# A change to a kernel

A Trainium2 kernel in raw Bass. Each change is traced through the code before it is run; then its result is given, and at the end why.

## The inputs

From the reference program:

~~~python
kernel_name = 'mk_flamingo_gated_d4_seqx_r4_a23e6f'
~~~

The reference program's inputs, by name, type and shape:

~~~text
x: float32 [8, 256, 256]
ctx_1024: float32 [8, 256, 256]
mask_BxS2_bf1: bool [8, 256]
g_xattn: float32 [4]
g_ffn: float32 [4]
L0_ffn_w_gate: float32 [704, 256]
L0_ffn_w_up: float32 [704, 256]
L0_ffn_w_down: float32 [256, 704]
L1_xattn_Wq: float32 [256, 1024]
L1_xattn_Wk: float32 [256, 1024]
L1_xattn_Wv: float32 [256, 1024]
L1_xattn_Wo: float32 [1024, 256]
L1_xattn_bo: float32 [256]
L1_ffn_gate_W: float32 [8, 256]
L1_ffn_w1_e: float32 [8, 256, 1024]
L1_ffn_w3_e: float32 [8, 256, 1024]
L1_ffn_w2_e: float32 [8, 1024, 256]
L1_ffn_w1_s: float32 [8, 256, 128]
L1_ffn_w3_s: float32 [8, 256, 128]
L1_ffn_w2_s: float32 [8, 128, 256]
L2_xattn_W_out: float32 [256, 256]
L2_xattn_b_out: float32 [256]
L2_ffn_w_gate: float32 [768, 256]
L2_ffn_w_up: float32 [768, 256]
L2_ffn_w_down: float32 [256, 768]
L3_ffn_w_gate: float32 [1024, 256]
L3_ffn_w_up: float32 [1024, 256]
L3_ffn_w_down: float32 [256, 1024]
~~~

## The kernel

This version passes the check below. Parts that the changes do not touch are left out, as marked.

~~~python
from contextlib import ExitStack
import concourse.bass as bass
from concourse import mybir
P = 128
F32 = mybir.dt.float32
F32R = mybir.dt.float32r
BF16 = mybir.dt.bfloat16
U32 = mybir.dt.uint32
I32 = mybir.dt.int32
U8 = mybir.dt.uint8
ALU = mybir.AluOpType
ACT = mybir.ActivationFunctionType
AX = mybir.AxisListType
B, S, D = 8, 256, 256
TILES = B * S // P
KD = D // P
# ... lines 17 to 20 left out
class Chain:
    def __init__(self, sem, per):
        self.sem, self.per = sem, per
    def turn(self, eng, n):
        self.eng, self.n, self.j = eng, n, 0
        return self
    def link(self, ins):
        ins.then_inc(self.sem, 1)
        self.j += 1
        assert self.j <= self.per
        self.eng.wait_ge(self.sem, self.n * self.per + self.j)
# ... lines 32 to 34 left out
    def sb(self, name, shape, dt=F32):
        return self.ctx.enter_context(self.nc.sbuf_tensor(name, shape, dt))
    def sem(self, name):
        return self.ctx.enter_context(self.nc.semaphore(name))
# ... lines 39 to 57 left out
    def sb(self, name, shape, dt=F32):
        return self.ctx.enter_context(self.nc.sbuf_tensor(f"{self.name}_{name}", shape, dt))
    def ps(self, name, shape, dt=F32):
        return self.ctx.enter_context(self.nc.psum_tensor(f"{self.name}_{name}", shape, dt))
    def sem(self, name):
        self.sems.append(self.nc.alloc_semaphore(f"{self.name}_{name}"))
        return self.sems[-1]
# ... lines 65 to 80 left out
    def turn(u, par):
        for lag, step in steps:
            if not isinstance(u, int) or 0 <= u - lag < n:
                step(u - lag, (par - lag) % 2)
    first = most + 2 + most % 2
# ... lines 86 to 100 left out
        self.core, self.nc = core, core.nc
# ... lines 102 to 108 left out
        self.done = st.sem("ln_done")
    def vector_stats(self, dve, t, par, x_done=None):
# ... lines 111 to 135 left out
def later(t):
    return not isinstance(t, int) or t >= 2
def transpose_weights(nc, pe, act, parts, ps, ident, ready, filled, copied):
    for g, (blocks, out) in enumerate(parts):
# ... lines 140 to 152 left out
        self.ps = [st.ps(f"{name}{k}", [P, 512]) for k in range(n)]
# ... lines 154 to 157 left out
        self.banks, self.eng = banks, eng
        self.base, self.count, self.pos = [0] * banks.n, [0] * banks.n, 0
# ... lines 160 to 165 left out
        for _ in range(uses):
# ... lines 167 to 173 left out
        use = self.use()
# ... lines 175 to 185 left out
        before = [b + c for b, c in zip(self.base, self.count)]
        self.base, self.count, self.pos = [i * e + b for e, b in zip(each, before)], [0] * self.banks.n, 0
# ... lines 188 to 193 left out
        st = Stage(nc, ctx, "load")
        norm = Norm(core, st)
        x_in, const_a, g_in = [st.sem(f"x_in{h}") for h in range(4)], st.sem("const_a"), st.sem("g_in")
        tanh_done = st.sem("tanh_done")
        graw = st.sb("graw", [P, 8])
        block = ctx.enter_context(nc.Block())
        @block.sync
        def _(sp):
            for h in range(4):
                q = TILES // 4
                sp.dma_start(core.x[:, h * q:(h + 1) * q, :],
                             ins["x"].rearrange("b (h p) d -> p (b h) d", p=P)[:, h * q:(h + 1) * q, :]
                             ).then_inc(x_in[h], 16)
        @block.scalar
        def _(act):
            act.dma_start(graw[:, 0:4], ins["g_xattn"].partition_broadcast(P)).then_inc(g_in, 16)
            act.dma_start(graw[:, 4:8], ins["g_ffn"].partition_broadcast(P)).then_inc(g_in, 16)
            act.wait_ge(g_in, 32)
            nc.scalar.activation(core.tg[:, :], graw[:, :], ACT.Tanh).then_inc(tanh_done, 1)
            act.wait_ge(tanh_done, 1)
        @block.gpsimd
        def _(pool):
            nc.gpsimd.memset(core.minus_half[:, :], -0.5).then_inc(const_a, 1)
            nc.gpsimd.memset(core.eps[:, :], LN_EPS)
            nc.gpsimd.memset(core.ident[:, :], 0.0).then_inc(const_a, 1)
            pool.wait_ge(const_a, 2)
            nc.gpsimd.affine_select(out=core.ident[:, :], in_=core.ident[:, :], compare_op=ALU.not_equal, fill=1.0,
                                    base=0, pattern=[[-1, P]], channel_multiplier=1).then_inc(const_a, 1)
            norm.gpsimd_all(pool)
# ... lines 223 to 250 left out
        st = Stage(nc, ctx, "fa")
# ... lines 252 to 268 left out
        block = ctx.enter_context(nc.Block())
# ... lines 270 to 272 left out
        def _(sp):
            load_batches(sp, core, ins, xs, xs_in, lambda e, n: e.wait_ge(scores, n),
                         cs, cs_in, lambda e, n: e.wait_ge(scores, n))
# ... lines 276 to 326 left out
        def _(pool):
            norm.gpsimd_all(pool)
# ... lines 329 to 360 left out
    def __init__(self, nc, st, name, width, bufs=2):
# ... lines 362 to 375 left out
        def blocks(ap):
            return ap.rearrange("p (b k) -> p b k", k=self.BLOCK)
# ... lines 378 to 393 left out
    def gpsimd(self, pool, n, par, dst, dst_free=None):
# ... lines 395 to 406 left out
def stage_fp4_ffn(nc, core, ins):
    tg = core.tg[:, 4:5]
    FF = ins["L0_ffn_w_gate"].shape[0]
# ... lines 410 to 422 left out
            ps = st.ps("ps", [P, 2, 4 * P])
# ... lines 424 to 438 left out
            def _(sp):
                for w, name in enumerate(("L0_ffn_w_gate", "L0_ffn_w_up")):
                    sp.dma_start(nat[:, w, 0:FT - 1, :], ins[name][0:FULL, :].rearrange("(r p) k -> p r k", p=P)
                                 ).then_inc(w_in[w], 16)
                    sp.dma_start(nat[0:FF - FULL, w, FT - 1, :], ins[name][FULL:FF, :]).then_inc(w_in[w], 16)
                sp.dma_start(natd[:, :, 0:FF], ins["L0_ffn_w_down"].rearrange("(r p) k -> p r k", p=P)
                             ).then_inc(w_in[2], 16)
# ... lines 446 to 456 left out
            def _(pool):
                nc.gpsimd.memset(nat[FF - FULL:P, :, FT - 1, :], 0.0).then_inc(padded, 1)
                pool.wait_ge(padded, 1)
                nc.gpsimd.memset(natdq[:, :, FF:FP], 0.0).then_inc(padded, 1)
                for w in range(2):
                    quant.gpsimd(pool, w, w, natq[:, w, :, :].rearrange("p r k -> p (r k)"))
                for r in range(2):
                    quantd.gpsimd(pool, r, r, natdq[:, r, 0:FF])
            @block.tensor
            def _(pe):
                pe.wait_ge(padded, 2)
                transpose_weights(nc, pe, None, parts, ps, core.ident[:, :], ready, filled, copied)
            @block.scalar
            def _(act):
                transpose_weights(nc, None, act, parts, ps, core.ident[:, :], ready, filled, copied)
# ... lines 472 to 587 left out
def stage_cross_attention(nc, core, ins):
    HEADS, DH = 16, 64
    INNER = HEADS * DH
    PAIRS = HEADS // 2
    GROUP = 4
# ... lines 593 to 597 left out
        st = Stage(nc, ctx, "ca")
# ... lines 599 to 625 left out
        block = ctx.enter_context(nc.Block())
# ... lines 627 to 863 left out
        def _(pool):
            nc.gpsimd.memset(qT[:, :, :, :], 0.0).then_inc(const, 1)
            pool.wait_ge(bias_ready, 1)
            with pool.Fori(0, TILES) as t:
                nc.gpsimd.tensor_tensor(core.x[:, t, :], core.x[:, t, :], bias[:, :], ALU.add).then_inc(bias_added, 1)
            norm.gpsimd_all(pool)
# ... lines 870 to 880 left out
        keep = Stage(nc, outer, "moe")
# ... lines 882 to 899 left out
            both = st.sb("both", [P, TILES, E], BF16)
            before = st.sb("before", [P, P], BF16)
# ... lines 902 to 1066 left out
def moe_experts(nc, core, ins, x_list, y_list, table, slot):
# ... lines 1068 to 1071 left out
    with ExitStack() as ctx:
        st = Stage(nc, ctx, "me")
# ... lines 1074 to 1086 left out
        y_ps, y_ready, y_out = st.sem("y_ps"), st.sem("y_ready"), st.sem("y_out")
        scattered = st.sem("scattered")
        block = ctx.enter_context(nc.Block())
        LAST = TILES * 3 + E
# ... lines 1091 to 1189 left out
            def store_y(t, turns):
                act.wait_ge(y_ready, turns)
                act.dma_start(y_tiles[:, t, :], y[:, :]).then_inc(y_out, 16)
# ... lines 1193 to 1224 left out
        def _(pool):
            for t in range(TILES):
                for j in range(slot.shape[2]):
                    nc.gpsimd.indirect_dma_start(
                        out=x_list, out_offset=bass.IndirectOffsetOnAxis(ap=slot[:, t, j:j + 1], axis=0),
                        in_=core.xn[:, t, :], in_offset=None).then_inc(scattered, 16)
            pool.wait_ge(scattered, 16 * slot.shape[1] * slot.shape[2])
# ... lines 1232 to 1234 left out
        st = Stage(nc, ctx, "mc")
# ... lines 1236 to 1240 left out
        block = ctx.enter_context(nc.Block())
        @block.sync
        def _(sp):
            sp.dma_start(shared[:, :, :], y_list[0:TILES * P, :].rearrange("(t p) d -> p t d", p=P)
                         ).then_inc(shared_in, 16)
# ... lines 1246 to 1277 left out
def stage_local_attention(nc, core, ins):
    HEADS, W = 16, 64
    DH = D // HEADS
    PAIRS = HEADS // 2
    PK = PAIRS // KD
    UNITS = S // W
# ... lines 1284 to 1286 left out
    with ExitStack() as ctx:
        st = Stage(nc, ctx, "la")
# ... lines 1289 to 1293 left out
        own = st.sb("own", [P, 8])
# ... lines 1295 to 1313 left out
        block = ctx.enter_context(nc.Block())
# ... lines 1315 to 1345 left out
        PER = (2 * UNITS, 2 * UNITS, UNITS, 4)
# ... lines 1347 to 1373 left out
        def _(pe):
# ... lines 1375 to 1409 left out
            def turn(b, par, nb):
# ... lines 1411 to 1449 left out
        def _(act):
# ... lines 1451 to 1472 left out
            def turn(b, par, nb):
# ... lines 1474 to 1538 left out
        def _(pool):
# ... lines 1540 to 1545 left out
            nc.gpsimd.affine_select(out=own[:, :], in_=own[:, :], compare_op=ALU.is_ge, fill=0.0, base=0,
                                    pattern=[[-DH, 8]], channel_multiplier=1).then_inc(const, 1)
            pool.wait_ge(const, 6)
            nc.gpsimd.affine_select(out=own[:, :], in_=own[:, :], compare_op=ALU.is_ge, fill=0.0, base=DH - 1,
                                    pattern=[[DH, 8]], channel_multiplier=-1).then_inc(const, 1)
            for h in range(2):
                pool.wait_ge(const, 7 + h)
                half = masks[h * W:(h + 1) * W, :, :, :]
                nc.gpsimd.affine_select(out=half, in_=half, compare_op=ALU.is_ge, fill=NEG, base=W,
                                        pattern=[[0, 2], [0, 4], [-1, P]], channel_multiplier=1).then_inc(const, 1)
# ... lines 1556 to 1564 left out
            def spread(b, par, nb):
# ... lines 1566 to 1589 left out
def stage_int_ffn(nc, core, ins):
    FF = ins["L2_ffn_w_gate"].shape[0]
# ... lines 1592 to 1594 left out
    with ExitStack() as outer:
        keep = Stage(nc, outer, "if")
# ... lines 1597 to 1601 left out
        with ExitStack() as ctx:
# ... lines 1603 to 1609 left out
            ps = st.ps("ps", [P, 2, 512])
# ... lines 1611 to 1626 left out
            def _(sp):
                for w, name in enumerate(("L2_ffn_w_gate", "L2_ffn_w_up", "L2_ffn_w_down")):
                    cols = ins[name].shape[1]
                    sp.dma_start(nat[w].rearrange("p (r k) -> p r k", k=cols),
                                 ins[name].rearrange("(r p) k -> p r k", p=P)).then_inc(w_in[w], 16)
            @block.vector
            def _(dve):
# ... lines 1634 to 1637 left out
                for w in range(3):
                    def blocks(ap):
                        return ap.rearrange("p (b k) -> p b k", k=BLOCK)
# ... lines 1641 to 1656 left out
            def _(pool):
                pool.wait_ge(x_max, 1)
                nc.gpsimd.partition_all_reduce(xall[:, :], xmax[:, :], P, bass.bass_isa.ReduceOp.max
                                               ).then_inc(x_all, 1)
            @block.tensor
            def _(pe):
                transpose_weights(nc, pe, None, parts, ps, core.ident[:, :], ready, filled, copied)
            @block.scalar
            def _(act):
                transpose_weights(nc, None, act, parts, ps, core.ident[:, :], ready, filled, copied)
# ... lines 1667 to 1669 left out
def int_gate_up(nc, core, wT, scal, gate, up):
    FF = gate.shape[2]
    HALF = FF // 2
    with ExitStack() as ctx:
        st = Stage(nc, ctx, "ig")
# ... lines 1675 to 1677 left out
        reach = st.sb("reach", [P, 2])
        ps_x = st.ps("ps_x", [P, 512])
        ps = [st.ps(f"ps{j}", [P, 512]) for j in range(4)]
# ... lines 1681 to 1683 left out
        maxed, merged, reached, ends = st.sem("maxed"), st.sem("merged"), st.sem("reached"), Chain(st.sem("ends"), 12)
        block = ctx.enter_context(nc.Block())
# ... lines 1686 to 1709 left out
        def _(act):
# ... lines 1711 to 1716 left out
            def keep(t, par):
# ... lines 1718 to 1725 left out
        def _(dve):
# ... lines 1727 to 1736 left out
            def maxima(t, par):
# ... lines 1738 to 1742 left out
                nc.vector.tensor_tensor(all_max[:, :], all_max[:, :], tile_max[:, par, :], ALU.max
                                        ).then_inc(merged, 1)
                dve.wait_ge(merged, t + 1)
# ... lines 1746 to 1754 left out
        def _(pool):
            pool.wait_ge(ends.sem, 1)
            nc.gpsimd.partition_all_reduce(reach[:, :], most[:, :], P, bass.bass_isa.ReduceOp.max).then_inc(reached, 1)
def int_gating(nc, core, scal, magic, gate, up):
    FF = gate.shape[2]
    SIG = 65536.0
    for phase in range(2):
        with ExitStack() as ctx:
            st = Stage(nc, ctx, f"ip{phase}")
            a, b, c, d, gi = (st.sb(n, [P, 2, FF]) for n in ("a", "b", "c", "d", "gi"))
            tile_max, all_max, reach = st.sb("tile_max", [P, 2]), st.sb("all_max", [P, 1]), st.sb("reach", [P, 1])
# ... lines 1766 to 1768 left out
            product, maxed, merged, reached = (st.sem(n) for n in ("product", "maxed", "merged", "reached"))
            ends = Chain(st.sem("ends"), 12)
# ... lines 1771 to 1773 left out
            def _(act):
                nc.scalar.preload_act_table(ACT.Sigmoid)
                def first(t, par):
# ... lines 1777 to 1794 left out
            def _(dve):
                nc.vector.memset(all_max[:, :], 0.0).then_inc(cleared, 1)
                dve.wait_ge(cleared, 1)
                def integers(t, par):
# ... lines 1799 to 1802 left out
                    if later(t):
                        dve.wait_ge(product, t - 1)
# ... lines 1805 to 1810 left out
                def sigmoid(t, par):
                    dve.wait_ge(sm_ready, t + 1)
                    if later(t):
                        dve.wait_ge(product, t - 1)
                    nc.vector.tensor_scalar(d[:, par, :], c[:, par, :], MAGIC, SIG - 1.0, ALU.subtract, ALU.min
                                            ).then_inc(si_ready, 1)
                def maxima(t, par):
                    dve.wait_ge(product, t + 1)
# ... lines 1819 to 1822 left out
                    nc.vector.tensor_tensor(all_max[:, :], all_max[:, :], tile_max[:, par:par + 1], ALU.max
                                            ).then_inc(merged, 1)
                    dve.wait_ge(merged, t + 1)
# ... lines 1826 to 1845 left out
            def _(pool):
                def body(t, par):
# ... lines 1848 to 1853 left out
                    nc.gpsimd.tensor_tensor(gate[:, t, :], gi[:, par, :], other, ALU.mult).then_inc(product, 1)
# ... lines 1855 to 1858 left out
def int_down(nc, core, tg, wdT, scal, magic, gate):
    FF = gate.shape[2]
    FT = FF // P
    with ExitStack() as ctx:
        st = Stage(nc, ctx, "id")
# ... lines 1864 to 1870 left out
        block = ctx.enter_context(nc.Block())
        @block.scalar
        def _(act):
# ... lines 1874 to 1878 left out
            def back(t, par):
                for c in range(2):
                    act.wait_ge(h_ps, 2 * t + c + 1)
                    if later(t):
                        act.wait_ge(out_ps, t - 1)
                    nc.scalar.activation(hT[:, par, 3 * c:3 * c + 3, :].rearrange("p k n -> p (k n)"),
                                         ps_h[c][:, 0:3 * P], ACT.Copy).then_inc(hT_ready, 1)
            schedule(act, TILES, ((0, front), (2, back)))
        @block.tensor
        def _(pe):
            def front(t, par):
                pe.wait_ge(h_ready, t + 1)
                if not isinstance(t, int) or t >= 1:
                    pe.wait_ge(hT_ready, 2 * t)
                for c in range(2):
                    for j in range(3):
                        f = 3 * c + j
                        last = nc.tensor.transpose(ps_h[c][:, j * P:(j + 1) * P], h[:, par, f * P:(f + 1) * P],
                                                   core.ident[:, :])
                    last.then_inc(h_ps, 1)
            def back(t, par):
                if later(t):
# ... lines 1901 to 1910 left out
        def _(dve):
            def front(t, par):
                dve.wait_ge(a_ready, t + 1)
                if later(t):
# ... lines 1915 to 1919 left out
                residual(nc, dve, core, scal[:, 16:17], ps_o[par][:, 0:D], t, x_done)
                norm.vector_stats(dve, t, par, x_done)
            schedule(dve, TILES, ((1, front), (3, back), (4, lambda t, par: norm.vector_apply(dve, t, par))))
        @block.gpsimd
# ... lines 1924 to 1947 stand in the diff
        xT, cT = st.sb("xT", [P, 2, KD, S]), st.sb("cT", [P, 2, KD, D])
        gs = st.sb("gs", [P, 2, 2, S])
        ps_x, ps_c, ps_p, ps_g = (st.ps(n, [P, 2, 2, S]) for n in ("ps_x", "ps_c", "ps_p", "ps_g"))
# ... lines 1951 to 1972 stand in the diff
                pe.wait_ge(xs_in[par], 16 * (b // 2 + 1))
                pe.wait_ge(cs_in[par], 16 * (b // 2 + 1))
                if later(b):
                    pe.wait_ge(xT_ready, b - 1)
                    pe.wait_ge(cT_ready, b - 1)
                for src, ps in ((xs, ps_x), (cs, ps_c)):
                    for kt in range(KD):
                        for h in range(2):
                            last = nc.tensor.transpose(ps[:, par, kt, h * P:(h + 1) * P],
                                                       src[:, par, h, kt * P:(kt + 1) * P], core.ident[:, :])
                last.then_inc(turned, 1)
            def back(b, par):
                pe.wait_ge(xT_ready, b + 1)
                pe.wait_ge(cT_ready, b + 1)
                if later(b):
# ... lines 1988 to 1994 left out
                last.then_inc(products, 1)
            pipeline(pe, B, front, back)
        @block.scalar
        def _(act):
            def front(b, par):
                act.wait_ge(turned, b + 1)
                if later(b):
                    act.wait_ge(products, b - 1)
                nc.scalar.activation(xT[:, par, :, :], ps_x[:, par, :, :], ACT.Copy).then_inc(xT_ready, 1)
            def back(b, par):
                act.wait_ge(products, b + 1)
                if later(b):
                    act.wait_ge(g_out[par], 16 * (b // 2))
                nc.scalar.activation(gs[:, par, :, :], ps_g[:, par, :, :], ACT.Copy, scale=LR).then_inc(gs_ready, 1)
            def store(b, par):
                act.wait_ge(gs_ready, b + 1)
                act.dma_start(gd[bass.ds(b, 1), 0:S * S].rearrange("o (h p t) -> p (o h) t", p=P, t=S),
                              gs[:, par, :, :]).then_inc(g_out[par], 16)
# ... lines 2013 to 2017 left out
        def _(dve):
            def front(b, par):
                dve.wait_ge(turned, b + 1)
                if later(b):
                    dve.wait_ge(products, b - 1)
                nc.vector.tensor_copy(cT[:, par, :, :], ps_c[:, par, :, :]).then_inc(cT_ready, 1)
            def back(b, par):
                dve.wait_ge(products, b + 1)
# ... lines 2026 to 2238 stand in the diff
        st = Stage(nc, ctx, "so")
        norm = Norm(core, st)
        ps = [st.ps(f"ps{j}", [P, 512]) for j in range(4)]
        y_ps, x_done = st.sem("y_ps"), st.sem("x_done")
        block = ctx.enter_context(nc.Block())
        @block.tensor
        def _(pe):
            for t in range(TILES):
                b, half = divmod(t, 2)
                if t >= 4:
                    pe.wait_ge(x_done, t - 3)
                for h in range(KD):
                    last = nc.tensor.transpose(ps[t % 4][:, h * P:(h + 1) * P],
                                               y_all[:, h, b, half * P:(half + 1) * P], core.ident[:, :])
                last.then_inc(y_ps, 1)
        @block.vector
        def _(dve):
# ... lines 2256 to 2262 left out
            with dve.Fori(0, TILES // 4 - 1) as i:
# ... lines 2264 to 2271 left out
        def _(pool):
            norm.gpsimd_all(pool)
def stage_bit_ffn(nc, core, ins):
    FF = ins["L3_ffn_w_gate"].shape[0]
# ... lines 2276 to 2278 left out
    with ExitStack() as outer:
        keep = Stage(nc, outer, "bf")
        wT = keep.sb("wT", [P, 2, KD, FF], BF16)
# ... lines 2282 to 2288 left out
        with ExitStack() as ctx:
# ... lines 2290 to 2292 left out
            part, total = st.sb("part", [P, 3]), st.sb("total", [P, 3])
            inv = st.sb("inv", [P, 3])
            ps = st.ps("ps", [P, 2, 2 * 512], BF16)
            w_in = [st.sem(f"w_in{w}") for w in range(3)]
            steps = Chain(st.sem("steps"), 40)
# ... lines 2298 to 2311 left out
            def _(sp):
                for w, name in enumerate(("L3_ffn_w_gate", "L3_ffn_w_up", "L3_ffn_w_down")):
                    cols = ins[name].shape[1]
                    sp.dma_start(nat[w][:, :].rearrange("p (r k) -> p r k", k=cols),
                                 ins[name].rearrange("(r p) k -> p r k", p=P)).then_inc(w_in[w], 16)
            @block.vector
            def _(dve):
# ... lines 2319 to 2321 left out
                nc.vector.tensor_copy(ident16[:, :], core.ident[:, :]).then_inc(ones_ready, 1)
# ... lines 2323 to 2342 left out
            def _(pool):
                pool.wait_ge(summed, 3)
                nc.gpsimd.partition_all_reduce(total[:, :], part[:, :], P, bass.bass_isa.ReduceOp.add
                                               ).then_inc(reduced, 1)
            @block.tensor
            def _(pe):
                pe.wait_ge(ones_ready, 3)
                transpose_weights(nc, pe, None, parts, ps, ident16[:, :], ready, filled, copied)
            @block.scalar
            def _(act):
                act.wait_ge(ones_ready, 3)
                for w in range(3):
                    act.wait_ge(clipped, w + 1)
                    nc.scalar.activation(tern[w][:, :], nat[w][:, :], ACT.Identity, bias=magic[:, 1:2]
                                         ).then_inc(tern_ready, 1)
                transpose_weights(nc, None, act, parts, ps, ident16[:, :], ready, filled, copied)
        bit_tiles(nc, core, wT, wdT, ident16, magic, xr, xs, wscale, c_up, c_out)
def bit_tiles(nc, core, wT, wdT, ident16, magic, xr, xs, wscale, c_up, c_out):
    FF = wT.shape[3]
# ... lines 2362 to 2364 left out
    with ExitStack() as ctx:
        st = Stage(nc, ctx, "bt")
# ... lines 2367 to 2369 left out
        hi = st.sb("hi", [P, 2, FF], BF16)
# ... lines 2371 to 2385 left out
        block = ctx.enter_context(nc.Block())
# ... lines 2387 to 2417 left out
        def _(pool):
            def body(t, par):
# ... lines 2420 to 2429 left out
        def _(dve):
# ... lines 2431 to 2436 left out
            def product(t, par):
# ... lines 2438 to 2463 left out
            def add(t, par):
# ... lines 2465 to 2505 left out
def build(nc, ins, out, stages=99):
    with ExitStack() as ctx:
        core = Core(nc, ctx)
        core.x = core.sb("x_res", [P, TILES, D])
        core.xn = core.sb("x_norm", [P, TILES, D])
        core.ident = core.sb("ident", [P, P])
        core.minus_half = core.sb("minus_half", [P, 1])
        core.eps = core.sb("eps", [P, 1])
        core.carrier = core.sb("carrier", [P, CARRIERS])
        core.tg = core.sb("tanh_g", [P, 8])
# ... lines 2516 to 2520 left out
        st = Stage(nc, ctx, "store")
        stored = st.sem("stored")
        block = ctx.enter_context(nc.Block())
        @block.sync
        def _(sp):
            sp.dma_start(out.rearrange("b (h p) d -> p (b h) d", p=P), core.x[:, :, :]).then_inc(stored, 16)
            sp.wait_ge(stored, 16)
# ... lines 2528 to 2548 left out
~~~

## The check

Each version is built for the chip and then run in the instruction-level simulator with its race detector on. The run must end, and the outputs must be finite and agree with the reference within bounds. A version can fail by a data race, a semaphore race, a deadlock, NaN or inf, wrong values, a read of memory that it has not written, or a refusal by the build. The simulator fills memory that was never written with NaN and refuses most reads of bytes that still belong to an earlier tile.

## Change 1, to the kernel above

~~~diff
--- before.py
+++ after.py
@@ -1924,24 +1924,23 @@
         def _(pool):
             norm.gpsimd_all(pool)
 def stage_scan(nc, core, ins):
-    TB = 16
-    NBLK = S // TB
+    TB, TG = 16, 4
+    NBLK, NG = S // TB, S // TG
     LR = 1.0 / D
-    GROUP = TB * B
-    assert GROUP == P
-    ROW = TB * S + TB
-    gd = nc.dram_tensor("scan_g", [B, NBLK * ROW], F32, kind="Internal").ap()
-    gdiag = nc.dram_tensor("scan_g_diag", [NBLK, B, TB, TB], F32, kind="Internal").ap()
+    ROW = TG * S + TG
+    PAIRS = NBLK * (NBLK + 1) // 2
+    gd = nc.dram_tensor("scan_g", [B, NG * ROW], F32, kind="Internal").ap()
+    band = nc.dram_tensor("scan_g_band", [NG, B, TG, 2 * TG], F32, kind="Internal").ap()
     with ExitStack() as outer:
         keep = Stage(nc, outer, "sc")
         p0 = keep.sb("p0", [P, KD, B, S])
-        gp = keep.sb("gp", [P, NBLK, S])
+        gm = keep.sb("gm", [P, PAIRS, B, TB])
         y_all = keep.sb("y_all", [P, KD, B, S])
-        scan_products(nc, core, ins, gd, gdiag, p0, gp, LR, TB)
-        scan_steps(nc, core, gdiag, p0, gp, y_all, LR, TB)
+        scan_products(nc, core, ins, gd, band, p0, gm, LR, TG)
+        scan_steps(nc, core, gd, band, p0, gm, y_all, LR, TB, TG)
         scan_output(nc, core, y_all)
-def scan_products(nc, core, ins, gd, gdiag, p0, gp, LR, TB):
-    NBLK = S // TB
+def scan_products(nc, core, ins, gd, band, p0, gm, LR, TG):
+    NG = S // TG
     with ExitStack() as ctx:
         st = Stage(nc, ctx, "sp")
         xs, cs = st.sb("xs", [P, 2, 2, D]), st.sb("cs", [P, 2, 2, D])
@@ -1951,22 +1950,22 @@
         xs_in, cs_in, g_out = [[st.sem(f"{n}{j}") for j in range(2)] for n in ("xs_in", "cs_in", "g_out")]
         turned, xT_ready, cT_ready, products, p0_ready, gs_ready = (st.sem(n) for n in (
             "turned", "xT_ready", "cT_ready", "products", "p0_ready", "gs_ready"))
-        diag_out, gp_in = st.sem("diag_out"), st.sem("gp_in")
+        band_out, gm_clear = st.sem("band_out"), st.sem("gm_clear")
         block = ctx.enter_context(nc.Block())
         @block.sync
         def _(sp):
             load_batches(sp, core, ins, xs, xs_in, lambda e, n: e.wait_ge(turned, n),
                          cs, cs_in, lambda e, n: e.wait_ge(turned, n))
-            for par in range(2):
-                sp.wait_ge(g_out[par], 16 * B // 2)
             for b in range(B):
-                rows = gd[b, :].rearrange("(k r) -> k r", k=NBLK)[:, 0:TB * S].rearrange("k (s t) -> k s t", t=S)
-                sp.dma_start(gdiag[:, b, :, :], rows[:, :, 0:TB]).then_inc(diag_out, 16)
-            for b in range(B):
-                sp.dma_start(gp[b * TB:(b + 1) * TB, :, :],
-                             gd[b, 0:S * S].rearrange("(k s t) -> s k t", s=TB, t=S)).then_inc(gp_in, 16)
-            sp.wait_ge(diag_out, 16 * B)
-            sp.wait_ge(gp_in, 16 * B)
+                sp.wait_ge(g_out[b % 2], 16 * (b // 2 + 1))
+                rows = gd[b, :].rearrange("(n r) -> n r", n=NG)[:, 0:TG * S].rearrange("n (i t) -> n i t", t=S)
+                sp.dma_start(band[0:NG - 1, b, :, :], rows[0:NG - 1, :, 0:2 * TG]).then_inc(band_out, 16)
+                sp.dma_start(band[NG - 1, b, :, 0:TG], rows[NG - 1, :, 0:TG]).then_inc(band_out, 16)
+            sp.wait_ge(band_out, 2 * 16 * B)
+        @block.gpsimd
+        def _(pool):
+            nc.gpsimd.memset(gm[:, :, :, :], 0.0).then_inc(gm_clear, 1)
+            pool.wait_ge(gm_clear, 1)
         @block.tensor
         def _(pe):
             def front(b, par):
@@ -2026,213 +2025,213 @@
                 nc.vector.tensor_scalar(p0[:, :, bass.ds(b, 1), :].rearrange("p h o t -> p (h o) t"),
                                         ps_p[:, par, :, :], 1.0, None, ALU.mult).then_inc(p0_ready, 1)
             pipeline(dve, B, front, back)
-def scan_steps(nc, core, gdiag, p0, gp, y_all, LR, TB):
-    NBLK = S // TB
-    EARLY = TB - 4
+def scan_steps(nc, core, gd, band, p0, gm, y_all, LR, TB, TG):
+    NBLK, NG = S // TB, S // TG
+    PER = TB // TG
     C = KD * B
+    SENT = NG - 2
+    SPLIT = (0, 1, 2)
     with ExitStack() as ctx:
         st = Stage(nc, ctx, "ss")
-        g = st.sb("g", [P, 2, B, TB, TB])
-        mask = st.sb("mask", [P, B])
-        gm = st.sb("gm", [P, 2, NBLK, B, TB])
-        v = st.sb("v", [P, C, TB])
-        y = st.sb("y", [P, 2, C, TB])
-        nq = st.sb("nq", [P, C, TB])
-        part = st.sb("part", [P, 2, C])
-        adds = st.sb("adds", [P, 2, C, TB])
-        left = st.sb("left", [P, C, TB])
-        a = st.sb("a", [P, C, TB + 1])
-        ra = st.sb("ra", [P, C, TB])
-        z = st.sb("z", [P, C, TB])
+        gb = st.sb("gb", [P, 2, PER, B, TG, 2 * TG])
+        v = st.sb("v", [P, C, S])
+        nq = st.sb("nq", [P, 2, C])
+        adds = st.sb("adds", [P, 2, C, 2 * TG])
+        left = st.sb("left", [P, 2, C, 2 * TG])
+        far = st.sb("far", [P, C, TG])
+        az = st.sb("az", [P, 2, C, 1 + TG])
+        ra = st.sb("ra", [P, C])
+        z = st.sb("z", [P, 2, KD, TG, B])
         zT = st.sb("zT", [P, NBLK, KD, P])
-        ps_z = [st.ps(f"ps_z{h}", [P, 512]) for h in range(KD)]
+        ps_z = [st.ps(f"ps_z{j}", [P, 512]) for j in range(2)]
         acc = [st.ps(f"acc{j}", [P, KD, 512]) for j in range(2)]
-        mask_steps = Chain(st.sem("mask_steps"), 3)
-        g_in = [st.sem(f"g_in{j}") for j in range(2)]
-        gm_ready, acc_ready, z_ps, zT_ready, z_early, z_ready = (st.sem(n) for n in (
-            "gm_ready", "acc_ready", "z_ps", "zT_ready", "z_early", "z_ready"))
-        v_ready, v_all, y_ready, y_stored = (st.sem(n) for n in ("v_ready", "v_all", "y_ready", "y_stored"))
-        adds_ready, ra_ready = st.sem("adds_ready"), st.sem("ra_ready")
+        gb_in = [st.sem(f"gb_in{j}") for j in range(2)]
+        gm_in = [st.sem(f"gm_in{n}") for n in range(NBLK)]
+        v_ready, y_ready, yz_ready, z_ready = (st.sem(n) for n in ("v_ready", "y_ready", "yz_ready", "z_ready"))
+        z_ps, zT_ready, acc_ready, merged = (st.sem(n) for n in ("z_ps", "zT_ready", "acc_ready", "merged"))
         own = st.sem("own")
-        OWN = 4 * (TB - 1) + 2 + 2 * (TB - 2) + 2
         block = ctx.enter_context(nc.Block())
-        def blocks(eng, body):
-            body(0, 0)
-            body(1, 1)
-            with eng.Fori(0, NBLK // 2 - 2) as i:
-                body(2 * i + 2, 0)
-                body(2 * i + 3, 1)
-            body(NBLK - 2, 0)
-            body(NBLK - 1, 1)
-        def is_last(k):
-            return isinstance(k, int) and k == NBLK - 1
         def by_batch(ap):
             return ap.rearrange("p (h b) -> p h b", b=B) if len(ap.shape) == 2 else ap.rearrange(
                 "p (h b) t -> p h b t", b=B)
+        def pair(n, k):
+            return n * (n + 1) // 2 + k
         @block.sync
         def _(sp):
-            def body(k, par):
-                if later(k):
-                    sp.wait_ge(v_ready, TB * (k - 1))
-                sp.dma_start(g[:, par, :, :, :].rearrange("p b s t -> p (b s t)"),
-                             gdiag.rearrange("k b s t -> k (b s t)")[bass.ds(k, 1), :].rearrange("o n -> (o n)")
-                             .partition_broadcast(P)).then_inc(g_in[par], 16)
-            blocks(sp, body)
+            def load_band(k):
+                groups = band.rearrange("n b i c -> n (b i c)")
+                full = PER if k < NBLK - 1 else PER - 1
+                sp.dma_start(gb[:, k % 2, 0:full, :, :, :].rearrange("p g b i c -> p (g b i c)"),
+                             groups[PER * k:PER * k + full, :].rearrange("n r -> (n r)").partition_broadcast(P)
+                             ).then_inc(gb_in[k % 2], 16)
+                if full < PER:
+                    sp.dma_start(gb[:, k % 2, full, :, :, 0:TG],
+                                 band[NG - 1, :, :, 0:TG].partition_broadcast(P)).then_inc(gb_in[k % 2], 16)
+            def load_gm(n):
+                for b in range(B):
+                    rows = gd[b, 0:S * S].rearrange("(k s t) -> s k t", s=TB, t=S)
+                    sp.dma_start(gm[b:P:B, pair(n, 0):pair(n, n) + 1, b, :],
+                                 rows[:, 0:n + 1, TB * n:TB * (n + 1)]).then_inc(gm_in[n], 16)
+            load_band(0)
+            load_gm(0)
+            load_band(1)
+            load_gm(1)
+            for k in range(2, NBLK):
+                load_gm(k)
+                sp.wait_ge(v_ready, TB * (k - 1) + 1)
+                load_band(k)
         @block.scalar
         def _(act):
             nc.scalar.preload_act_table(ACT.Sigmoid)
-            def body(k, par):
-                if later(k):
-                    act.wait_ge(y_stored, k - 1)
-                for j in range(TB):
-                    act.wait_ge(v_ready, TB * k + j + 1)
-                    nc.scalar.activation(y[:, par, :, j], v[:, :, j], ACT.Sigmoid).then_inc(y_ready, 1)
-            blocks(act, body)
+            for t in range(S):
+                m, i = divmod(t, TG)
+                act.wait_ge(v_ready, t + 1)
+                nc.scalar.activation(y_all[:, :, :, t], by_batch(v[:, :, t]), ACT.Sigmoid).then_inc(y_ready, 1)
+                if m < SENT:
+                    if i == 0 and m >= 2:
+                        act.wait_ge(z_ready, m - 1)
+                    nc.scalar.activation(az[:, m % 2, :, 1 + i], v[:, :, t], ACT.Sigmoid).then_inc(yz_ready, 1)
+                if i == 1 and 0 < m <= SENT:
+                    k, g = divmod(m - 1, PER)
+                    rows = slice(32 * g, 32 * (g + 1))
+                    act.wait_ge(z_ps, m)
+                    nc.scalar.activation(zT[rows, k, :, :].rearrange("p h n -> p (h n)"),
+                                         ps_z[(m - 1) % 2][rows, 0:KD * P], ACT.Copy).then_inc(zT_ready, 1)
         @block.vector
         def _(dve):
             count = [0]
-            def step(k, ins):
+            def step(ins):
                 ins.then_inc(own, 1)
                 count[0] += 1
-                return OWN * k + count[0]
-            def result(k):
-                dve.wait_ge(own, OWN * k + count[0])
-            def first_v(k, par):
-                for lo, hi, done in ((0, 2, v_ready), (2, TB, v_all)):
-                    if isinstance(k, int) and k == 0:
-                        ins = nc.vector.tensor_copy(by_batch(v[:, :, :])[:, :, :, lo:hi], p0[:, :, :, lo:hi])
+                return count[0]
+            def product(out, t, c0, c1):
+                m, i = divmod(t, TG)
+                k, g = divmod(m, PER)
+                return nc.vector.tensor_tensor(
+                    by_batch(out), gb[:, k % 2, g, :, i, c0:c1].unsqueeze(1).broadcast_to([P, KD, B, c1 - c0]),
+                    y_all[:, :, :, t:t + 1].broadcast_to([P, KD, B, c1 - c0]), ALU.mult)
+            def decayed(out, t, src, n):
+                return nc.vector.scalar_tensor_tensor(
+                    out, nq[:, t % 2, :].unsqueeze(2).broadcast_to([P, C, n]), 1.0, src, ALU.add, ALU.mult)
+            def token(t):
+                m, i = divmod(t, TG)
+                behind = TG - 1 - i
+                reach = behind if m == NG - 1 else behind + TG
+                old = behind if i == 0 else reach
+                yt = y_all[:, :, :, t]
+                if t % TB == 0:
+                    k = t // TB
+                    dve.wait_ge(gb_in[k % 2], 16 * (k // 2 + 1) + (16 if k == NBLK - 1 else 0))
+                dve.wait_ge(y_ready, t + 1)
+                if reach == 0:
+                    return
+                nq_done = step(nc.vector.scalar_tensor_tensor(by_batch(nq[:, t % 2, :]), yt, -LR, yt,
+                                                              ALU.mult, ALU.mult))
+                adds_done = step(product(adds[:, t % 2, :, 0:old], t, i + 1, i + 1 + old))
+                first = 1 if i in SPLIT else old
+                dve.wait_ge(own, nq_done)
+                left_done = step(decayed(left[:, t % 2, :, 0:first], t, v[:, :, t + 1:t + 1 + first], first))
+                if m < NG - 1:
+                    if i == 0:
+                        a_done = step(decayed(az[:, m % 2, :, 0:1], t, az[:, 1 - m % 2, :, 0:1], 1))
                     else:
-                        ins = nc.vector.tensor_tensor(
-                            by_batch(v[:, :, :])[:, :, :, lo:hi],
-                            acc[par][:, :, 0:P].rearrange("p h (b t) -> p h b t", b=B)[:, :, :, lo:hi],
-                            by_batch(a[:, :, 0:1]).broadcast_to([P, KD, B, hi - lo]), ALU.mult)
-                    ins.then_inc(done, 1)
-            def weigh(k, par, lo, hi):
-                return nc.vector.tensor_tensor(z[:, :, lo:hi], y[:, par, :, lo:hi], ra[:, :, lo:hi], ALU.mult)
-            def token(k, par, j):
-                yj = y[:, par, :, j]
-                dve.wait_ge(y_ready, TB * k + j + 1)
-                step(k, nc.vector.scalar_tensor_tensor(nq[:, :, j], yj, -LR, yj, ALU.mult, ALU.mult))
-                nq_done = OWN * k + count[0]
-                if j < TB - 1:
-                    step(k, nc.vector.tensor_tensor(by_batch(part[:, 0, :]),
-                                                    g[:, par, :, j, j + 1].unsqueeze(1).broadcast_to([P, KD, B]),
-                                                    by_batch(yj), ALU.mult))
-                dve.wait_ge(own, nq_done)
-                if j < TB - 1:
-                    left_done = step(k, nc.vector.scalar_tensor_tensor(part[:, 1, :], nq[:, :, j], 1.0,
-                                                                       v[:, :, j + 1], ALU.add, ALU.mult))
-                step(k, nc.vector.scalar_tensor_tensor(a[:, :, j + 1], nq[:, :, j], 1.0, a[:, :, j],
-                                                       ALU.add, ALU.mult))
-                if j < TB - 1:
+                        n = 1 + i if m < SENT else 1
+                        if n > 1:
+                            dve.wait_ge(yz_ready, t)
+                        a_done = step(decayed(az[:, m % 2, :, 0:n], t, az[:, m % 2, :, 0:n], n))
+                dve.wait_ge(own, left_done)
+                nc.vector.tensor_tensor(v[:, :, t + 1:t + 1 + first], adds[:, t % 2, :, 0:first],
+                                        left[:, t % 2, :, 0:first], ALU.add).then_inc(v_ready, 1)
+                if old > first:
+                    left_done = step(decayed(left[:, t % 2, :, first:old], t, v[:, :, t + 1 + first:t + 1 + old],
+                                             old - first))
+                if i == 2 and m < NG - 1:
+                    c0 = (m + 1) % PER * TG
+                    if m == 0:
+                        past = p0[:, :, :, TG:2 * TG]
+                    else:
+                        past = acc[(m + 1) // PER % 2][:, :, 0:P].rearrange("p h (b t) -> p h b t", b=B)[
+                            :, :, :, c0:c0 + TG]
+                        dve.wait_ge(acc_ready, m)
+                    dve.wait_ge(own, a_done)
+                    nc.vector.tensor_tensor(by_batch(far[:, :, :]), past,
+                                            by_batch(az[:, m % 2, :, 0:1]).broadcast_to([P, KD, B, TG]), ALU.mult
+                                            ).then_inc(merged, 1)
+                if old > first:
                     dve.wait_ge(own, left_done)
-                    nc.vector.tensor_tensor(v[:, :, j + 1], part[:, 0, :], part[:, 1, :], ALU.add
-                                            ).then_inc(v_ready, 1)
-                rest = TB - (j + 2)
-                if rest > 0:
-                    if j == 0:
-                        dve.wait_ge(v_all, k + 1)
-                    dve.wait_ge(adds_ready, (TB - 2) * k + j + 1)
-                    step(k, nc.vector.scalar_tensor_tensor(
-                        left[:, :, 0:rest], nq[:, :, j:j + 1].broadcast_to([P, C, rest]), 1.0,
-                        v[:, :, j + 2:TB], ALU.add, ALU.mult))
-                    result(k)
-                    step(k, nc.vector.tensor_tensor(v[:, :, j + 2:TB], left[:, :, 0:rest],
-                                                    adds[:, j % 2, :, 0:rest], ALU.add))
-                if j == EARLY and not is_last(k):
-                    nc.vector.reciprocal(ra[:, :, 0:EARLY], a[:, :, 1:EARLY + 1]).then_inc(ra_ready, 1)
-            def body(k, par):
-                count[0] = 0
-                if isinstance(k, int) and k == 0:
-                    nc.vector.memset(a[:, :, 0:1], 1.0)
-                else:
-                    dve.wait_ge(acc_ready, k)
-                first_v(k, par)
-                dve.wait_ge(g_in[par], 16 * (k // 2 + 1))
-                dve.wait_ge(v_ready, TB * k + 1)
-                for j in range(TB):
-                    token(k, par, j)
-                if not is_last(k):
-                    result(k)
-                    n = step(k, nc.vector.reciprocal(ra[:, :, EARLY:TB], a[:, :, EARLY + 1:TB + 1]))
-                    step(k, nc.vector.tensor_copy(a[:, :, 0], a[:, :, TB]))
-                    dve.wait_ge(own, n)
-                    weigh(k, par, EARLY, TB).then_inc(z_ready, 1)
-                    assert count[0] == OWN, count
-                    result(k)
-                    for h in range(KD):
-                        dve.wait_ge(z_ps, KD * k + h + 1)
-                        nc.vector.tensor_scalar(zT[:, bass.ds(k, 1), h, :].rearrange("p o n -> p (o n)"),
-                                                ps_z[h][:, 0:P], 1.0, None, ALU.mult).then_inc(zT_ready, 1)
-            blocks(dve, body)
-        @block.gpsimd
-        def _(pool):
-            link = mask_steps.turn(pool, 0).link
-            link(nc.gpsimd.memset(mask[:, :], 1.0))
-            link(nc.gpsimd.affine_select(out=mask[:, :], in_=mask[:, :], compare_op=ALU.is_ge, fill=0.0, base=0,
-                                         pattern=[[-TB, B]], channel_multiplier=1))
-            link(nc.gpsimd.affine_select(out=mask[:, :], in_=mask[:, :], compare_op=ALU.is_ge, fill=0.0,
-                                         base=TB - 1, pattern=[[TB, B]], channel_multiplier=-1))
-            SLICES = 8
-            def spread(k, par, s0, n):
-                return nc.gpsimd.tensor_tensor(
-                    gm[:, par, s0:s0 + n, :, :],
-                    gp[:, s0:s0 + n, bass.ds(TB * k, TB)].unsqueeze(2).broadcast_to([P, n, B, TB]),
-                    mask[:, :].unsqueeze(1).unsqueeze(3).broadcast_to([P, n, B, TB]), ALU.mult)
-            def store_y(k, par):
-                nc.gpsimd.tensor_copy(y_all[:, :, :, bass.ds(TB * k, TB)].rearrange("p h b t -> p (h b) t"),
-                                      y[:, par, :, :]).then_inc(y_stored, 1)
-            def body(k, par):
-                for j in range(TB - 2):
-                    rest = TB - (j + 2)
-                    pool.wait_ge(y_ready, TB * k + j + 1)
-                    if j == 0:
-                        pool.wait_ge(g_in[par], 16 * (k // 2 + 1))
-                    nc.gpsimd.tensor_tensor(by_batch(adds[:, j % 2, :, :])[:, :, :, 0:rest],
-                                            g[:, par, :, j, j + 2:TB].unsqueeze(1).broadcast_to([P, KD, B, rest]),
-                                            by_batch(y[:, par, :, j:j + 1]).broadcast_to([P, KD, B, rest]), ALU.mult
-                                            ).then_inc(adds_ready, 1)
-                    n = j - (TB - 2 - SLICES)
-                    if n >= 0 and not (isinstance(k, int) and k + 2 >= NBLK):
-                        last = spread(k + 2, par, n * NBLK // SLICES, NBLK // SLICES)
-                        if n == SLICES - 1:
-                            last.then_inc(gm_ready, 1)
-                    if j == 4 and not (isinstance(k, int) and k == 0):
-                        store_y(k - 1, 1 - par)
-                    if j == EARLY and not is_last(k):
-                        pool.wait_ge(ra_ready, k + 1)
-                        nc.gpsimd.tensor_tensor(z[:, :, 0:EARLY], y[:, par, :, 0:EARLY], ra[:, :, 0:EARLY], ALU.mult
-                                                ).then_inc(z_early, 1)
-            spread(1, 1, 0, 1).then_inc(gm_ready, 1)
-            blocks(pool, body)
-            pool.wait_ge(y_ready, S)
-            store_y(NBLK - 1, 1)
+                    rest_done = step(nc.vector.tensor_tensor(v[:, :, t + 1 + first:t + 1 + old],
+                                                             adds[:, t % 2, :, first:old],
+                                                             left[:, t % 2, :, first:old], ALU.add))
+                if i == 0 and m < NG - 1:
+                    step(product(v[:, :, TG * (m + 1):TG * (m + 2)], t, TG, 2 * TG))
+                if i == 2 and m < NG - 1:
+                    dve.wait_ge(own, rest_done)
+                    dve.wait_ge(merged, m + 1)
+                    cols = v[:, :, TG * (m + 1):TG * (m + 2)]
+                    step(nc.vector.tensor_tensor(cols, cols, far[:, :, :], ALU.add))
+                if i == TG - 1 and m < SENT:
+                    dve.wait_ge(own, a_done)
+                    ra_done = step(nc.vector.reciprocal(ra[:, :], az[:, m % 2, :, 0]))
+                    dve.wait_ge(own, ra_done)
+                    dve.wait_ge(yz_ready, t + 1)
+                    if m >= 2:
+                        dve.wait_ge(z_ps, m - 1)
+                    nc.vector.tensor_tensor(z[:, m % 2, :, :, :].rearrange("p h i b -> p h b i"),
+                                            by_batch(az[:, m % 2, :, 1:1 + TG]),
+                                            by_batch(ra[:, :].unsqueeze(2)).broadcast_to([P, KD, B, TG]), ALU.mult
+                                            ).then_inc(z_ready, 1)
+            step(nc.vector.memset(az[:, 1, :, 0:1], 1.0))
+            nc.vector.tensor_copy(by_batch(v[:, :, 0:TG]), p0[:, :, :, 0:TG]).then_inc(v_ready, 1)
+            for t in range(S):
+                token(t)
         @block.tensor
         def _(pe):
-            for n in range(1, NBLK):
-                par = n % 2
-                def products(s, h):
-                    return nc.tensor.matmul(acc[par][:, h, 0:P], zT[:, s, h, :],
-                                            gm[:, par, s, :, :].rearrange("p b t -> p (b t)"),
-                                            start=False, stop=(s == n - 1))
-                if n >= 3:
-                    pe.wait_ge(v_all, n - 1)
+            def start_block(n):
                 for h in range(KD):
-                    nc.tensor.matmul(acc[par][:, h, 0:P], core.ident[:, :], p0[:, h, :, TB * n:TB * (n + 1)],
-                                     start=True, stop=False)
-                pe.wait_ge(gm_ready, n)
-                for s in range(n - 1):
-                    for h in range(KD):
-                        products(s, h)
-                pe.wait_ge(z_early, n)
-                pe.wait_ge(z_ready, n)
+                    nc.tensor.matmul(acc[n % 2][:, h, 0:P], core.ident[:, :], p0[:, h, :, TB * n:TB * (n + 1)],
+                                     start=True, stop=True, skip_group_check=True)
+            def whole(n, k):
                 for h in range(KD):
-                    nc.tensor.transpose(ps_z[h][:, 0:P], z[:, h * B:(h + 1) * B, :].rearrange("p b t -> p (b t)"),
-                                        core.ident[:, :]).then_inc(z_ps, 1)
+                    nc.tensor.matmul(acc[n % 2][:, h, 0:P], zT[:, k, h, :],
+                                     gm[:, pair(n, k), :, :].rearrange("p b t -> p (b t)"),
+                                     start=False, stop=True, skip_group_check=True)
+            def group(n, m, c0):
+                k, g = divmod(m, PER)
+                rows = slice(32 * g, 32 * (g + 1))
                 for h in range(KD):
-                    pe.wait_ge(zT_ready, KD * (n - 1) + h + 1)
-                    last = products(n - 1, h)
-                last.then_inc(acc_ready, 1)
+                    last = nc.tensor.matmul(
+                        acc[n % 2][:, h, 0:P].rearrange("p (b t) -> p b t", b=B)[:, :, c0:TB],
+                        zT[rows, k, h, :], gm[rows, pair(n, k), :, c0:TB],
+                        start=False, stop=True, skip_group_check=True)
+                return last
+            pe.wait_ge(gm_in[0], 16 * B)
+            start_block(0)
+            for m in range(SENT):
+                k, g = divmod(m, PER)
+                rows = slice(32 * g, 32 * (g + 1))
+                pe.wait_ge(z_ready, m + 1)
+                if m >= 2:
+                    pe.wait_ge(zT_ready, m - 1)
+                for h in range(KD):
+                    last = nc.tensor.matmul(ps_z[m % 2][rows, h * P:(h + 1) * P],
+                                            z[:, m % 2, h, :, :].rearrange("p i b -> p (i b)"), core.ident[:, :],
+                                            start=True, stop=True)
+                last.then_inc(z_ps, 1)
+                pe.wait_ge(zT_ready, m + 1)
+                if g < 2:
+                    group(k, m, TG * (g + 2)).then_inc(acc_ready, 1)
+                else:
+                    group(k + 1, m, 0).then_inc(acc_ready, 1)
+                if k + 1 < NBLK and g < 2:
+                    if g == 0:
+                        pe.wait_ge(gm_in[k + 1], 16 * B)
+                        if k >= 1:
+                            pe.wait_ge(merged, TB // TG * k - 1)
+                        start_block(k + 1)
+                    group(k + 1, m, 0)
+                if k + 1 < NBLK:
+                    for s in range(g * k // PER, (g + 1) * k // PER):
+                        whole(k + 1, s)
 def scan_output(nc, core, y_all):
     tg = core.tg[:, 3:4]
     with ExitStack() as ctx:
~~~

### Trace

1. Hunks in order.
- `stage_scan`: adds `TG = 4`, `NG = 64`, `PAIRS = 136`; `gd` has row pitch `ROW = TG*S + TG = 1028`; `band` replaces `gdiag`; `gm [P,136,8,16]` replaces `gp`.
- `scan_products`: SP copies band strips per batch; `gpsimd` clears `gm`; semaphores `band_out`, `gm_clear`.
- `scan_steps`: a new schedule unrolled over 256 tokens in 64 groups. It has SBUF `gb`, `v`, `nq`, `adds`, `left`, `far`, `az`, `ra`, `z`, `zT`, PSUM `ps_z[2]`, `acc[2]` with two banks each, and semaphores `gb_in`, `gm_in`, `v_ready`, `y_ready`, `yz_ready`, `z_ready`, `z_ps`, `zT_ready`, `acc_ready`, `merged`, `own`. The Pool body is gone.

2. Space. `p0` 16384, `gm` 136*128*4 = 69632, `y_all` 16384, `gb` 8192, `v` 16384, `zT` 16384, the rest about 4 KiB. With `core.x` and `core.xn` the total is near 180 KiB, well below 208. PSUM takes 2 + 4 = 6 banks. It fits.

3. Do the band indices stay inside `gd`? Element (n,i,t) lies at 1028n + 256i + t, which is G[4n+i, 4n+t]. For n=62 the last column is 248+7 = 255. For n=63 only `0:TG` is taken, ending at 64764+768+4 = 65536. In bounds. SP waits `g_out[b % 2] >= 16*(b//2+1)`; ACT's `back` waits for the previous store of that parity before reusing `gs`, so increments of two stores do not mix there.

4. Is `gm` fully defined? Pool's memset is waited with `gm_clear`, then the 8 DMAs of `gm_in[n]` write partitions `b:P:B`, that is 8s+b. `z` is laid out `(i b)`, so transposed row 32g+8i+b equals 8s+b. The layouts match. PE waits `16 * B` = 128, the whole sum of that semaphore. Defined.

5. `gb` reuse: `sp.wait_ge(v_ready, TB*(k-1)+1)`. Token t raises `v_ready` to t+2, so 16(k-1)+1 comes from token 16(k-1)-1, the last of block k-2. Its `adds` product is covered, since `left_done` is a later count on `own` and is waited. The last block waits gb_in[1] >= 128+16 = 144, from 8+1 DMAs. Closed.

6. DVE's own hazards. At t=0: memset of `az[:,1]` is own 1, `nq` 2, `adds` 3; the wait for 2 also covers the memset. `left` is 4, `a` 5, and the wait before the `v` merge is 4, covering `adds`. The rest merge and the next group's product precede token 1's `nq`, whose wait covers them. At i=2 `far` waits `a_done`, and the `cols` addition waits `rest_done` and `merged`. Token i=3 waits its own `nq`, which is later than `cols`. No gap.

7. `az` and `z` between ACT and DVE: ACT's write at i=0, m>=2 waits `z_ready, m-1`, the read of group m-2. DVE reads ACT's column after `yz_ready, t`. `z` reuse waits `z_ps, m-1`. `ps_z` reuse waits `zT_ready, m-1`. All close.

8. Does the chain ACT, PE, DVE stall? Group m-1's z is made at token 4m-1; ACT copies zT at token 4m+1; PE then raises `acc_ready` to m; DVE needs it at token 4m+2. ACT at 4m+1 needs `v_ready` 4m+2, from token 4m, and for the zT copy `z_ps` m, from PE's pass m-1 on that z. There is no cycle. `start_block(k+1)` waits `merged, 4k-1`, raised at group 4k-2, the last read of that acc buffer. That also closes.

9. Operands: `zT[rows]` and `gm[rows]` both start at 32g, and the outputs of `ps_z` start at 32g; the Trainium skill's page on TensorE allows 0/32/64/96. Each output stays in one bank. Legal on the printed lines.

10. What must `acc` hold when DVE reads it? At i=2 of group m, `past` serves group m+1 and needs all groups up to m-1. The wait is `acc_ready, m`, raised by PE's pass m-1 on `group(k, m, TG*(g+2))` or `group(k+1, m, 0)`. Does everything needed precede this increment? The `whole(k + 1, s)` calls stand after it in each pass, split by `range(g*k//PER, (g+1)*k//PER)`.
- k=0 (m=0..3): all ranges are empty. Block 1 gets its groups from `group(1, m, 0)`. Fine.
- k=1 (m=4..7): g=0: (0,0), g=1: (0,0), g=2: (0,0), g=3: (0,1). So `whole(2, 0)` is issued in pass m=7, after that pass's `acc_ready` reaches 8.

11. The first read of block 2 is at m=7, token 30: (m+1)//4 = 2, acc[0], columns 0:4, wait `acc_ready, 7`. Pass 7 cannot start before `z_ready` 8, which comes at token 31. So that read lacks block 0's contribution entirely, on every schedule. The value of group 8 is finite but wrong.

12. The next read, at m=8 (token 34), takes acc[0] columns 4:8 after `acc_ready, 8`. PE raises 8 on the last matmul of `group(2, 7, 0)` and then issues `whole(2, 0)` into `acc[0][:, h, 0:P]`, all 128 columns. Does any wait order that write before or after the DVE read? PE's next increment is `z_ps` 9, in pass 8, which needs `z_ready` 9 from token 35. DVE waits nothing later than `acc_ready` 8; ACT's `zT_ready` 8 precedes the group matmul. Nor does PE wait on `merged` here, since the g==0 wait belongs to the other buffer's start. The write and the read are unordered.

13. A middle trip: k=3, g=2 gives range (1,2), so `whole(4, 1)` follows `acc_ready` 15 in pass 14, while DVE at m=15 reads acc[0] after `acc_ready, 15`. It is again unordered. At k=14, g=2 gives range(7,10), six 128-column matmuls after the increment. By the PSUM page of the Trainium skill, a TensorE write and a VectorE read in one bank and quadrant at once is a `PSUM_COLLISION`, so this is a bank hazard too.

14. Last trips: SENT=62; passes 60 and 61 have k=15, so the k+1 branch is skipped, and `group(15, m, TG*(g+2))` covers columns 8: and 12:. DVE at m=62 waits `acc_ready, 62`. The counts agree, with no hang at the tail.

15. Weighing. Two faults share one root, the placement of `whole` after the `acc_ready` count that the read awaits (7 at token 30, 8 at token 34). The missing sum at group 8 would show only when outputs are compared; the unordered PE write against the DVE read of acc[0] at token 34 is met by the race detector during the run. The expected failure is a data race on PSUM, with wrong values as the alternative if the detector stays quiet.

Verdict before the run: it fails with a data race (chance of passing: 5 in 100).

### Result

The version failed with a data race.

~~~text
PsumBankConflict: PSUM bank conflict (core 0): DVE READ(ss_acc0) and the earlier PE WRITE(ss_acc0) both use PSUM bank 2, partitions 0-31, and nothing orders them: the earlier instruction is PE instruction #6227 and engine DVE is only synchronized with PE instructions through #6226.
Prior Instruction I-15145 :  PE Matmult out=[dt.float32@ss_acc0_set:[[1024, 128], [1, 128]]] in=[dt.float32@sc_gm_set+384:[[17408, 128], [1, 128]], dt.float32@ss_zT_set:[[4096, 128], [1, 128]]] start_tensor_calc=False stop_tensor_calc=True tile_size=(128, 128) tile_position=(0, 0) 
Current Instruction I-11940 : DVE TensorTensor wait:S[ss_own]>=218 out=[dt.float32@ss_far_set:[[64, 128], [1, 64]]] in=[dt.float32@ss_acc0_set+4:[[1024, 128], [512, 2], [16, 8], [1, 4]], dt.float32@ss_az_set:[[160, 128], [5, 16], [0, 4]]] op=AluOpType.mult  update:S[ss_merged]++1
~~~

## Trying a fix

Steps 10, 12 and 15 found it: the write, `sc_gm_set+384` (3*128, pair(2, 0)), is `whole(2, 0)` of pass 7; the read, `ss_acc0_set+4`, is `far` at token 34. Every `whole` must precede the `acc_ready` of pass g=2; passes g<2 supply that while DVE's next read uses the other buffer.

~~~diff
--- before.py
+++ after.py
@@ -2230,6 +2230,5 @@
                         start_block(k + 1)
                     group(k + 1, m, 0)
-                if k + 1 < NBLK:
-                    for s in range(g * k // PER, (g + 1) * k // PER):
+                    for s in range(g * k // 2, (g + 1) * k // 2):
                         whole(k + 1, s)
 def scan_output(nc, core, y_all):
~~~

The two ranges join to 0..k, so block k+1 has all its sums before `acc_ready` reaches 4k+3, the count its first read awaits. After passes g=0 and g=1 the next DVE read is in acc[k % 2], the other banks. `zT` and `gm` are already waited for, and no count or space changes. A fault in later groups or the numerics, hidden by the stop at token 34, remains the main risk. Chance of passing: 88 in 100.

The patched version passed the check.

The run confirms that the conflict is gone and that the outputs agree with the reference; the patched version was not run on a chip. The patch cures the fault. It gives up the spread over four passes: at k = 14 each pass with g < 2 issues seven whole blocks, where no pass had more than four. "all its sums" is too wide: `group(k + 1, m, 0)` of pass 4k+3 comes after that count.

## Why change 1 failed

A wait on `acc_ready` covers the matmul that carried the increment and those queued before it, not those queued after. The message states the other half of the rule: two engines in one bank and quadrant need an order. Before the change, the last product of a block carried the increment, and PE waited on `v_all` before refilling a buffer. On the chip, the Trainium skill's PSUM page says, a TensorE write meeting a VectorE read there raises `PSUM_COLLISION` and corrupts reads.

The trace in hindsight. The forecast was right. Step 12 decided it: it named `whole(2, 0)` after `acc_ready` 8 against the token 34 read of `acc[0]`, the message's exact pair. Step 13's later case recounts too: `range(7, 10)` at k = 14, g = 2 gives six matmuls.

Step 11's second fault, the token 30 read waiting only for `acc_ready` 7 while `whole(2, 0)` comes in pass 7, follows from the code. Its wrong value was never compared, since the race stopped the simulator before the outputs were checked. The patched version does not have it: with k = 1, `whole(2, 0)` falls in pass 5 (g = 1, range 0 to 1), before `acc_ready` reaches 7.

To carry over. When matmuls that accumulate into a PSUM buffer are spread over loop passes, list for each pass what is issued after the semaphore increment, and check two things: that each of those matmuls is in another bank or quadrant than the read which the increment releases, or is ordered against that read by another wait; and that every term the reader needs is covered by the count it waits for.
